# Moving the spare max-score buffer from the scores bank to a paired FFN bank, and widening the steps that use it

A Trainium2 kernel in raw Bass, reviewed for correctness before it was run.

## The reference

~~~python
import numpy as np
import jax
import jax.numpy as jnp
def _softmax(x, axis=-1):
    return jax.nn.softmax(x, axis=axis)
def _gelu(x):
    return jax.nn.gelu(x, approximate=True)
def _silu(x):
    return jax.nn.silu(x)
def _sigmoid(x):
    return jax.nn.sigmoid(x)
def _layernorm(x, axis=-1, eps=1e-05):
    m = jnp.mean(x, axis=axis, keepdims=True)
    v = jnp.var(x, axis=axis, keepdims=True)
    return (x - m) / jnp.sqrt(v + eps)
def _scatter_add(tgt, idx, src, axis=0):
    return tgt.at[idx].add(src)
def _segment_sum(src, seg, n):
    return jax.ops.segment_sum(src, seg, n)
kernel_name = 'mk_flamingo_gated_d1_seqx_r8_15deea'
def setup_inputs(seed: int=0):
    np.random.seed(seed)
    _w = jnp.asarray
    def _rec_inputs():
        import jax
        import jax.numpy as jnp
        _rk = jax.random.key(seed)
        x = -0.0002928 + 1 * jax.random.normal(jax.random.fold_in(_rk, 1), (8, 256, 128), jnp.float32)
        _lenS = 256 - jax.random.randint(jax.random.fold_in(_rk, 7), (8,), 0, max(1, 256 // 4) + 1, jnp.int32)
        _lenS2 = 512 - jax.random.randint(jax.random.fold_in(_rk, 8), (8,), 0, max(1, 512 // 4) + 1, jnp.int32)
        _ctx_1024P = jax.random.normal(jax.random.fold_in(_rk, 11), (8, 16, 128), jnp.float32)
        _ctx_1024c = jax.random.dirichlet(jax.random.fold_in(_rk, 511), 0.3 * jnp.ones((16,), jnp.float32), (8, 512))
        _ctx_1024t = jnp.einsum('bsk,bkd->bsd', _ctx_1024c, _ctx_1024P)
        _ctx_1024t = _ctx_1024t * jax.lax.rsqrt(jnp.mean(jnp.square(_ctx_1024t)) + 1e-12) * 0.953939
        ctx_1024 = -1.39393e-06 + 0.999914 * (_ctx_1024t + 0.3 * jax.random.normal(jax.random.fold_in(_rk, 611), (8, 512, 128), jnp.float32))
        _validS = jnp.arange(256)[None, :] < _lenS[:, None]
        _validS2 = jnp.arange(512)[None, :] < _lenS2[:, None]
        _causal = jnp.tril(jnp.ones((256, 256), dtype=bool))
        mask_BxSxS2_bf0 = jnp.logical_not(jnp.ones((8, 256, 512), dtype=bool))
        _g = jax.random.normal(jax.random.fold_in(_rk, 9001), (2, 1), jnp.float32)
        _g = jnp.sign(_g) * jnp.maximum(jnp.abs(_g), 1.0) + (_g == 0) * 1.0
        g_xattn = _g[0]
        g_ffn = _g[1]
        return (x, ctx_1024, mask_BxSxS2_bf0, g_xattn, g_ffn)
    x, ctx_1024, mask_BxSxS2_bf0, g_xattn, g_ffn = _rec_inputs()
    def _L0_xattn_setup():
        import jax, jax.numpy as jnp
        import numpy as np
        D_MODEL = 128
        NUM_HEADS = 16
        D_K = D_MODEL // NUM_HEADS
        def _split_heads(x):
            B, S, _ = x.shape
            return x.reshape(B, S, NUM_HEADS, D_K).transpose(0, 2, 1, 3)
        key = jax.random.key(seed)
        ks = jax.random.split(key, 8)
        B, S = (2, 256)
        scale = 1.0 / np.sqrt(D_MODEL)
        return {'query': jax.random.normal(ks[0], (B, S, D_MODEL), jnp.float32), 'key': jax.random.normal(ks[1], (B, S, D_MODEL), jnp.float32), 'value': jax.random.normal(ks[2], (B, S, D_MODEL), jnp.float32), 'mask': jnp.zeros((B, S, S), dtype=bool), 'W_Q': jax.random.normal(ks[3], (D_MODEL, D_MODEL), jnp.float32) * scale, 'W_K': jax.random.normal(ks[4], (D_MODEL, D_MODEL), jnp.float32) * scale, 'W_V': jax.random.normal(ks[5], (D_MODEL, D_MODEL), jnp.float32) * scale, 'W_O': jax.random.normal(ks[6], (D_MODEL, D_MODEL), jnp.float32) * scale}
    _L0_xattn_all = _L0_xattn_setup()
    _L0_xattn_in = {k: v for k, v in _L0_xattn_all.items() if k in ('W_Q', 'W_K', 'W_V', 'W_O')}
    del _L0_xattn_all
    def _L0_ffn_setup():
        import jax, jax.numpy as jnp
        import numpy as np
        NUM_EXPERTS = 8
        TOP_K = 2
        key = jax.random.key(seed)
        ks = jax.random.split(key, 6)
        B, S, D, H, E = (4, 128, 128, 256, NUM_EXPERTS)
        x = jax.random.normal(ks[0], (B, S, D), dtype=jnp.float32)
        Wg = jax.random.normal(ks[1], (D, E), dtype=jnp.float32) * 0.02
        W1 = jax.random.normal(ks[2], (E, D, H), dtype=jnp.float32) * 0.02
        b1 = jax.random.normal(ks[3], (E, H), dtype=jnp.float32) * 0.02
        W2 = jax.random.normal(ks[4], (E, H, D), dtype=jnp.float32) * 0.02
        b2 = jax.random.normal(ks[5], (E, D), dtype=jnp.float32) * 0.02
        return {'x': x, 'Wg': Wg, 'W1': W1, 'b1': b1, 'W2': W2, 'b2': b2}
    _L0_ffn_all = _L0_ffn_setup()
    _L0_ffn_in = {k: v for k, v in _L0_ffn_all.items() if k in ('Wg', 'W1', 'b1', 'W2', 'b2')}
    del _L0_ffn_all
    return {'x': x, 'ctx_1024': ctx_1024, 'mask_BxSxS2_bf0': mask_BxSxS2_bf0, 'g_xattn': g_xattn, 'g_ffn': g_ffn, 'L0_xattn_W_Q': _L0_xattn_in['W_Q'], 'L0_xattn_W_K': _L0_xattn_in['W_K'], 'L0_xattn_W_V': _L0_xattn_in['W_V'], 'L0_xattn_W_O': _L0_xattn_in['W_O'], 'L0_ffn_Wg': _L0_ffn_in['Wg'], 'L0_ffn_W1': _L0_ffn_in['W1'], 'L0_ffn_b1': _L0_ffn_in['b1'], 'L0_ffn_W2': _L0_ffn_in['W2'], 'L0_ffn_b2': _L0_ffn_in['b2']}
def reference(x, ctx_1024, mask_BxSxS2_bf0, g_xattn, g_ffn, L0_xattn_W_Q, L0_xattn_W_K, L0_xattn_W_V, L0_xattn_W_O, L0_ffn_Wg, L0_ffn_W1, L0_ffn_b1, L0_ffn_W2, L0_ffn_b2):
    import jax
    import jax.numpy as jnp
    def _L0_xattn_ref(query, key, value, mask, W_Q, W_K, W_V, W_O):
        import jax, jax.numpy as jnp
        import numpy as np
        D_MODEL = 128
        NUM_HEADS = 16
        D_K = D_MODEL // NUM_HEADS
        def _split_heads(x):
            B, S, _ = x.shape
            return x.reshape(B, S, NUM_HEADS, D_K).transpose(0, 2, 1, 3)
        Q = _split_heads(jnp.einsum('bsd,ed->bse', query, W_Q))
        K = _split_heads(jnp.einsum('bsd,ed->bse', key, W_K))
        V = _split_heads(jnp.einsum('bsd,ed->bse', value, W_V))
        scores = jnp.einsum('bhqd,bhkd->bhqk', Q, K) / jnp.sqrt(jnp.float32(D_K))
        m = mask[:, None, :, :]
        scores = jnp.where(m, -jnp.inf, scores)
        attn = jax.nn.softmax(scores, axis=-1)
        attn = jnp.where(jnp.isnan(attn), 0.0, attn)
        out = jnp.einsum('bhqk,bhkd->bhqd', attn, V)
        B, H, S, _ = out.shape
        out = out.transpose(0, 2, 1, 3).reshape(B, S, D_MODEL)
        return jnp.einsum('bsd,ed->bse', out, W_O)
    def _L0_ffn_ref(x, Wg, W1, b1, W2, b2):
        import jax, jax.numpy as jnp
        import numpy as np
        NUM_EXPERTS = 8
        TOP_K = 2
        B, S, D = x.shape
        E, _, H = W1.shape
        OUT = W2.shape[2]
        xm = x.reshape(-1, D)
        logits = xm @ Wg
        probs = jax.nn.softmax(logits, axis=-1)
        topk_p, topk_i = jax.lax.top_k(probs, TOP_K)
        flat_e = topk_i.reshape(-1)
        flat_p = topk_p.reshape(-1)
        order = jnp.argsort(flat_e)
        tok_idx = order // TOP_K
        e_sorted = flat_e[order]
        p_sorted = flat_p[order]
        xs = xm[tok_idx]
        y = jnp.zeros((xs.shape[0], OUT), dtype=xs.dtype)
        for e in range(E):
            h = jax.nn.relu(xs @ W1[e] + b1[e])
            ye = h @ W2[e] + b2[e]
            m = (e_sorted == e)[:, None].astype(xs.dtype)
            y = y + m * ye
        y = y * p_sorted[:, None]
        out = jnp.zeros((B * S, OUT), dtype=y.dtype).at[tok_idx].add(y)
        return out.reshape(B, S, OUT)
    x = x + jnp.tanh(g_xattn[0]) * _L0_xattn_ref(_layernorm(x, axis=-1), ctx_1024, ctx_1024, mask_BxSxS2_bf0, L0_xattn_W_Q, L0_xattn_W_K, L0_xattn_W_V, L0_xattn_W_O)
    x = x + jnp.tanh(g_ffn[0]) * _L0_ffn_ref(_layernorm(x, axis=-1), L0_ffn_Wg, L0_ffn_W1, L0_ffn_b1, L0_ffn_W2, L0_ffn_b2)
    return x
_drawn_inputs = setup_inputs
def setup_inputs(seed=0):
    import zlib
    import numpy as np
    out = dict(_drawn_inputs(seed))
    spreads = {}
    factors = {'L0_ffn_Wg': 5.845,
     'L0_ffn_W1': 6.698,
     'L0_ffn_b1': 8.0,
     'L0_ffn_W2': 5.54,
     'L0_ffn_b2': 8.0}
    for name, (base, spread) in spreads.items():
        noise = np.random.default_rng([zlib.crc32(name.encode()), seed]).standard_normal(out[name].shape)
        drawn = base * np.exp(spread * noise) if base else spread * noise
        out[name] = jnp.asarray(drawn.astype(out[name].dtype))
    for name, factor in factors.items():
        out[name] = (out[name] * factor).astype(out[name].dtype)
    return out
~~~

## The kernel before

This version passed the check below.

Parts that the change does not touch are left out, as marked.

~~~python
from contextlib import ExitStack
import concourse.bass as bass
from concourse import mybir
F32 = mybir.dt.float32
BF16 = mybir.dt.bfloat16
U8 = mybir.dt.uint8
U32 = mybir.dt.uint32
I32 = mybir.dt.int32
ALU = mybir.AluOpType
ACT = mybir.ActivationFunctionType
AX_X = mybir.AxisListType.X
P = 128
B = 8
S = 256
S2 = 512
D = 128
H = 16
DK = D // H
QT = S // P
KC = S2 // P
PAIRS = H // 2
E = 8
HC = 2
VW = 32
UNITS = 2 * PAIRS
GROUPS = 4
SCALE = 1.0 / float(DK) ** 0.5
EPS = 1e-5
MASKED = -1e30
TWO_ONES = 1.0 + 0x3F80 * 2.0 ** -23
LOWEST = -1e29
Q_RUNS = [(0, 3, 1), (0, 2, 1), (0, 1, 1)]
K_RUNS = [(0, 1, 3), (1, 1, 2), (2, 1, 1)]
TERMS = 6
QK_ROWS = TERMS * DK
M_ROWS = 2
SCRATCH_DMAS = 2 * len(Q_RUNS)
STACK_DMAS = 2 * 2
MAX_DMAS = 2
HALF = PAIRS // 2
MX_UNITS = [(i, qt) for i in range(PAIRS) for qt in range(QT)]
HIDDEN_SLOTS = {11 + 2 * x: x for x in range(3)}
LATER_HIDDEN_SLOTS = {2 * x - 5: x for x in range(3, E)}
OUT_SLOTS = {14: 0}
LATER_OUT_SLOTS = {2 * x - 2: x for x in range(1, E)}
ADD_SLOTS = {4 * p + 1: p for p in range(E // 2)}
ROUTE_STEPS = 9
class Batch:
    def __init__(self, r, off):
        self.n = 2 * r + off
        self.turn = r + off // 2
        self.par = off % 2
        self.first = isinstance(self.n, int) and self.n == 0
        self.early = isinstance(self.n, int) and self.n < 2
    def tiles(self):
# ... lines 56 to 63 left out
def later_steps(engine, step):
    def at(r, off):
        return tuple(Batch(r, off + k) if not isinstance(r, int) or 0 <= off + k < B else None for k in (2, 1, 0, -1, -2))
    for s in (-1, 0, 1):
        step(*at(0, s))
# ... lines 69 to 73 left out
def build(nc, x, ctxT, mask, gates, wqT, wkT, wvT, woT, wg, w1, b1, w2, b2, eye, out):
    with ExitStack() as stack:
        def sb(name, shape, dt):
            return stack.enter_context(nc.sbuf_tensor(name, shape, dt))
        def sem(name):
            return stack.enter_context(nc.semaphore(name))
# ... lines 80 to 120 left out
        den = sb("den", [P, 16], F32)
        rden = sb("rden", [P, 16], F32)
        att_n = sb("att_n", [P, QT, D], F32)
        att_nT = sb("att_nT", [P, S], F32)
        h_sb = sb("h_sb", [P, 4, HC, S], F32)
        acc = [sb(f"acc{p}", [P, QT, D], F32) for p in range(2)]
        logit_top = sb("logit_top", [P, QT, 8], F32)
        logit_d = sb("logit_d", [P, QT, E], F32)
        expert_e = sb("expert_e", [P, QT, E], F32)
        expert_sum = sb("expert_sum", [P, QT], F32)
        expert_inv = sb("expert_inv", [P, QT], F32)
        expert_p = sb("expert_p", [P, QT, E], F32)
        top_p = sb("top_p", [P, QT, 8], F32)
        top_i = sb("top_i", [P, QT, 8], U32)
        top_f = sb("top_f", [P, QT, 2], F32)
        is_top = sb("is_top", [P, 2, QT, E], F32)
        chosen = sb("chosen", [P, QT, E], F32)
        expert_no = sb("expert_no", [P, QT, E], F32)
        route_w = [sb(f"route_w{p}", [P, QT, E], F32) for p in range(2)]
        route_wT = sb("route_wT", [E, S], F32)
        any_col = sb("any_col", [P, 1], F32)
        any_row = sb("any_row", [1, 1], F32)
        any_flag = sb("any_flag", [1, 1], I32)
        bank = [stack.enter_context(nc.psum_tensor(f"bank{i}", [P, 512], F32)) for i in range(4, 8)]
        st_bank = stack.enter_context(nc.psum_tensor("st_bank", [P, 2, 512], F32))
        mx_bank = stack.enter_context(nc.psum_tensor("mx_bank", [P, 2, 512], F32))
        av_bank, h_bank, y_bank, misc = bank
        k_scratch = nc.dram_tensor("k_scratch", [2, 2, TERMS * DK, PAIRS, S2], BF16, kind="Internal").ap()
        q_scratch = nc.dram_tensor("q_scratch", [2, 2, TERMS * DK, PAIRS, S], BF16, kind="Internal").ap()
        max_scratch = nc.dram_tensor("max_scratch", [2, 2, M_ROWS * 2 * HALF, S], BF16, kind="Internal").ap()
        x_in = sem("x_in")
        x_rest_in = sem("x_rest_in")
        w_in = sem("w_in")
        mask_in = sem("mask_in")
        ffn_in = sem("ffn_in")
        batch_mask_in = [sem(f"batch_mask_in{p}") for p in range(2)]
        ctx_in = [sem(f"ctx_in{p}") for p in range(2)]
        max_scratch_out = sem("max_scratch_out")
        q_scratch_out = sem("q_scratch_out")
        k_scratch_out = sem("k_scratch_out")
        stack_in = [[sem(f"stack_in{p}_{half}") for half in range(2)] for p in range(2)]
        neg_max_in = [[sem(f"neg_max_in{p}_{half}") for half in range(2)] for p in range(2)]
        out_done = sem("out_done")
        stack_ones = sem("stack_ones")
        v_filled = sem("v_filled")
        numbers_set = sem("numbers_set")
        eye_b_set = sem("eye_b_set")
        half_set = sem("half_set")
        gates_set = sem("gates_set")
        any_col_set = sem("any_col_set")
# ... lines 171 to 189 left out
        mx_mm = sem("mx_mm")
        mx_read = sem("mx_read")
        neg_max_step = sem("neg_max_step")
        neg_max_mm = sem("neg_max_mm")
# ... lines 194 to 224 left out
        out_ready = sem("out_ready")
        block = stack.enter_context(nc.Block())
        @block.sync
        def _(sp):
            x_tiles = x.rearrange("b (t p) d -> p (b t) d", p=P)
            mask_tiles = mask.rearrange("b (t p) k -> p (b t) k", p=P)
            def load_ctx(n):
                if not n.early:
                    hold(sp, v_mm, count(n, 1, -1))
                sp.dma_start(ctx_sb[n.par][:, :], ctxT[bass.ds(n.n, 1)].rearrange("b d k -> d (b k)")
                             ).then_inc(ctx_in[n.par], 16)
            def load_mask(n):
                if not n.early:
                    hold(sp, maskb_ready, count(n, 1, -1))
                sp.dma_start(mask_sb[n.par][:, :, :], mask_tiles[:, n.tiles(), :]).then_inc(batch_mask_in[n.par], 16)
# ... lines 240 to 247 left out
            def write_scratch(p):
                for parts, scratch, _, runs, high, low, written in jobs:
                    hold(sp, high, count(p, 1, 1))
                    hold(sp, low, count(p, 2, 2))
                    if not p.early:
                        hold(sp, stack_in[p.par][1], 16 * STACK_DMAS * p.turn)
                    for j in range(2):
# ... lines 255 to 263 left out
            def read_stacks(p, half):
                if p.early:
                    sp.wait_ge(stack_ones, 2)
                else:
                    hold(sp, st_mm, count(p, 2 * UNITS, -4 * UNITS + UNITS * (half + 1)))
                pairs = slice(half * HALF, (half + 1) * HALF)
                for _, scratch, rows, _, _, _, written in jobs:
# ... lines 271 to 274 left out
            def max_rows(a, half):
                hold(sp, neg_maxT_ready, count(a, 2, half + 1))
                if not a.early:
                    hold(sp, neg_max_in[a.par][half], 16 * MAX_DMAS * a.turn)
                sp.dma_start(max_scratch[a.par, half], neg_maxT[:, :]).then_inc(max_scratch_out, 16)
# ... lines 280 to 312 left out
        def _(gp):
# ... lines 314 to 323 left out
            def low_parts(a, parts, rest, rest_ready, low_ready, written):
                gp.wait_ge(rest_ready, count(a, 1, 1))
                if not a.first:
                    hold(gp, written, count(a, 16 * SCRATCH_DMAS, 0))
                gp.tensor_scalar(parts[:, 1, :], rest[:, :], 1.0, 1.0, ALU.mult, ALU.mult).then_inc(low_ready, 1)
# ... lines 329 to 333 left out
            def mask_bias(a):
                if not a.early:
                    gp.wait_ge(st_mm, count(a, 2 * UNITS, -2 * UNITS))
                hold(gp, batch_mask_in[a.par], 16 * (a.turn + 1))
                gp.tensor_scalar(maskb[a.par][:, :, :], mask_sb[a.par][:, :, :], MASKED, 1.0, ALU.mult, ALU.mult
                                 ).then_inc(maskb_ready, 1)
            def step(p, a, b, c, d):
                if p:
                    rstd(p, ln1_step, rstd1, rstd1_ready)
                if p and p.first:
                    constants()
                if a:
# ... lines 346 to 355 left out
        def _(pe):
            def transpose_x(p, b):
                pe.wait_ge(xn_ready, count(p, 1, 1))
                if p.first:
                    pe.wait_ge(w_in, 64)
                if b:
                    pe.wait_ge(neg_maxT_ready, count(b, 2, 2))
                for t in range(QT):
                    mm = pe.transpose(misc[:, t * P:(t + 1) * P], xn[:, t, :], eye_f[:, :])
                mm.then_inc(xnT_mm, 1)
            def project_q(p):
                pe.wait_ge(xnT_ready, count(p, 1, 1))
                pe.matmul(misc[:, 0:S], wq_sb[:, :], xnT[:, :], start=True, stop=True).then_inc(q_mm, 1)
            def project_k(p, c):
                pe.wait_ge(ctx_in[p.par], 16 * (p.turn + 1))
                pe.wait_ge(q_rest_ready, count(p, 1, 1))
                if c:
                    pe.wait_ge(att_n_ready, count(c, 2, 2))
                pe.matmul(misc[:, :], wk_sb[:, :], ctx_sb[p.par][:, :], start=True, stop=True).then_inc(k_mm, 1)
            def project_v(a, p, c):
                if c:
                    pe.wait_ge(att_nT_ready, count(c, 1, 1))
                elif p:
                    pe.wait_ge(k_rest_ready, count(p, 1, 1))
                for ch in range(KC):
                    mm = pe.matmul(misc[:, ch * P:(ch + 1) * P], ctx_sb[a.par][:, ch * P:(ch + 1) * P], wv_sb[:, :],
                                   start=True, stop=True)
                mm.then_inc(v_mm, 1)
            def max_scores(a, v, masked, spare):
                i, qt = MX_UNITS[v]
                if v % (UNITS // 2) == 0:
                    pe.wait_ge(stack_in[a.par][v // (UNITS // 2)], 16 * STACK_DMAS * (a.turn + 1))
                if v == 0:
                    if masked:
                        pe.wait_ge(eye_b_set, 1)
                        pe.wait_ge(maskb_ready, count(a, 1, 1))
                target = st_bank if spare and v % 2 else mx_bank
                if spare:
                    if v >= 2:
                        pe.wait_ge(mx_read, count(a, UNITS, v - 1))
                else:
                    pe.wait_ge(mx_read, count(a, UNITS, v))
                for j in range(2):
                    r0 = 64 * j
                    mm = pe.matmul(target[:, j, :], q_stack[a.par][r0:r0 + QK_ROWS, i, qt * P:(qt + 1) * P],
                                   k_stack[a.par][r0:r0 + QK_ROWS, i, :], start=True, stop=not masked)
                if masked:
                    for j in range(2):
                        mm = pe.matmul(target[:, j, :], eye_b[:, :], maskb[a.par][:, qt, :], start=False, stop=True)
                mm.then_inc(mx_mm, 1)
            def transpose_max(n, half, c, d):
                pe.wait_ge(neg_max_step, count(n, 6, 3 * (half + 1)))
                if half == 0:
                    pe.wait_ge(eye_b_set, 1)
                    if c:
                        pe.wait_ge(x2_ready, count(c, 1, 1))
                    else:
                        pe.wait_ge(v_ready, count(n, 1, 1))
                elif d:
                    pe.wait_ge(acc_set, count(d, 1, 1))
                elif c:
                    pe.wait_ge(att_n_ready, count(c, 2, 1))
                out_t = misc[:, :].bitcast(BF16)
                for t in range(QT):
                    mm = pe.transpose(out_t[0:M_ROWS * 2 * HALF, t * P:(t + 1) * P],
                                      neg_max_parts[:, t, :, :].rearrange("p m h -> p (m h)"), eye_b[:, :])
                mm.then_inc(neg_max_mm, 1)
            def scores(b, u, masked):
                i, half = divmod(u, 2)
                if u % (UNITS // 2) == 0:
                    pe.wait_ge(neg_max_in[b.par][u // (UNITS // 2)], 16 * MAX_DMAS * (b.turn + 1))
                if b.first and u == 0:
                    pe.wait_ge(mx_read, UNITS)
                else:
                    pe.wait_ge(probs_ready, count(b, 2 * UNITS, 2 * u))
                for cc in range(2):
                    for j in range(2):
                        r0, ch = 64 * j, 2 * half + cc
                        rows = QK_ROWS + M_ROWS
                        mm = pe.matmul(st_bank[:, j, cc * S:(cc + 1) * S],
                                       k_stack[b.par][r0:r0 + rows, i, ch * P:(ch + 1) * P],
                                       q_stack[b.par][r0:r0 + rows, i, :], start=True, stop=True, skip_group_check=masked)
                        if masked:
                            for t in range(QT):
                                mm = pe.matmul(st_bank[:, j, cc * S + t * P:cc * S + (t + 1) * P],
                                               maskb[b.par][:, t, ch * P:(ch + 1) * P], eye_b[:, :],
                                               start=False, stop=True, skip_group_check=True)
                        if cc == 1:
                            mm.then_inc(st_mm, 1)
            def values(b, g, ch):
                if ch == 0:
                    pe.wait_ge(probs_ready, count(b, 2 * UNITS, 8 * (g + 1)))
                    if g == 0:
                        pe.wait_ge(v_ready, count(b, 1, 1))
                    if g % 2 == 0 and not (b.first and g == 0):
                        pe.wait_ge(att_ready, count(b, 2, g // 2))
                for jj in range(4):
                    unit = 2 * (jj // 2) + ch // 2
                    cc = ch % 2
                    mm = pe.matmul(av_bank[VW * jj:VW * (jj + 1), (g % 2) * S:(g % 2 + 1) * S],
                                   v_sb[b.par][:, ch, 4 * g + jj, :],
                                   probs[:, g % 2, unit, jj % 2, cc * S:(cc + 1) * S],
# ... lines 458 to 460 left out
            def transpose_heads(n, hh, p, a, b, c, d):
                pe.wait_ge(att_ready, count(n, 2, hh + 1))
                if hh == 1:
# ... lines 464 to 467 left out
                    elif d:
                        pe.wait_ge(acc_set, count(d, 1, 1))
                else:
                    if c:
                        pe.wait_ge(logits_read, count(c, 1, 1))
                    elif a:
                        pe.wait_ge(neg_maxT_ready, count(a, 2, 1))
                for t in range(QT):
                    for gl in range(2):
                        k = 2 * t + gl
                        mm = pe.transpose(misc[:, k * P:(k + 1) * P], att_sb[:, gl, t * P:(t + 1) * P], eye_f[:, :])
                mm.then_inc(attT_mm, 1)
            def transpose_normed(c, p):
# ... lines 481 to 483 left out
                for t in range(QT):
                    mm = pe.transpose(misc[:, t * P:(t + 1) * P], att_n[:, t, :], eye_f[:, :])
                mm.then_inc(att_nT_mm, 1)
            def project_out(c, a):
                pe.wait_ge(att_nT_ready, count(c, 1, 1))
                if c.first:
                    pe.wait_ge(ffn_in, 16 * 7)
                if a:
                    pe.wait_ge(v_ready, count(a, 1, 1))
                for t in range(QT):
                    mm = pe.matmul(misc[:, t * P:(t + 1) * P], att_nT[:, t * P:(t + 1) * P], wo_sb[:, :],
                                   start=True, stop=True)
                mm.then_inc(proj_mm, 1)
            def transpose_x2(c, a):
# ... lines 498 to 500 left out
                for t in range(QT):
                    mm = pe.transpose(misc[:, t * P:(t + 1) * P], xn2[:, t, :], eye_f[:, :])
                mm.then_inc(xn2T_mm, 1)
            def gate(c):
                pe.wait_ge(xn2T_ready, count(c, 1, 1))
                for t in range(QT):
                    mm = pe.matmul(misc[:, t * E:(t + 1) * E], xn2T[c.par][:, t * P:(t + 1) * P], wg_sb[:, :],
                                   start=True, stop=True)
                mm.then_inc(logits_mm, 1)
            def transpose_route(c, b):
                pe.wait_ge(route_ready, count(c, 1, 1))
                if b:
                    pe.wait_ge(att_n_ready, count(b, 2, 1))
                for t in range(QT):
                    mm = pe.transpose(misc[0:E, t * P:(t + 1) * P], route_w[c.par][:, t, :], eye_f[:, :])
                mm.then_inc(routeT_mm, 1)
            def bias2(c):
                pe.wait_ge(routeT_ready, count(c, 1, 1))
                for t in range(QT):
                    mm = pe.matmul(misc[:, t * P:(t + 1) * P], route_wT[:, t * P:(t + 1) * P], b2_sb[:, :],
                                   start=True, stop=True)
                mm.then_inc(b2_mm, 1)
            def hidden(n, x_, spare):
                if x_ == 0:
                    pe.wait_ge(xn2T_ready, count(n, 1, 1))
                if spare:
                    bank_x = mx_bank[:, x_ % 2, :]
                    pe.wait_ge(mx_read, B * UNITS)
                    pe.wait_ge(h_ready, count(n, 2 * E, 2 * x_ - 2))
                else:
                    bank_x = h_bank[:, :]
                    if not (n.first and x_ == 0):
                        pe.wait_ge(h_ready, count(n, 2 * E, 2 * x_))
                for ch in range(HC):
                    mm = pe.matmul(bank_x[:, ch * S:(ch + 1) * S], w1_sb[:, x_, ch * P:(ch + 1) * P],
                                   xn2T[n.par][:, :], start=True, stop=True)
                mm.then_inc(h_mm, 1)
            def expert_out(n, x_):
                pe.wait_ge(h_ready, count(n, 2 * E, 2 * x_ + 2))
                el = x_ % 2
                if el == 0 and not (n.first and x_ == 0):
                    pe.wait_ge(acc_step, count(n, 2 * E, 2 * x_))
                for t in range(QT):
                    k = 2 * el + t
                    for ch in range(HC):
                        mm = pe.matmul(y_bank[:, k * P:(k + 1) * P], h_sb[:, x_ % 4, ch, t * P:(t + 1) * P],
                                       w2_sb[:, x_, ch, :], start=(ch == 0), stop=(ch == HC - 1))
                mm.then_inc(y_mm, 1)
            def step_of(masked):
                def step(p, a, b, c, d):
                    for slot in range(UNITS):
                        if b:
                            scores(b, slot, masked)
                        if a:
                            max_scores(a, slot, masked, spare=not b)
                        if slot < 4 and c:
                            values(c, 3, slot)
                        if slot >= 4 and b:
                            values(b, slot // 4 - 1, slot % 4)
                        if c and slot in HIDDEN_SLOTS:
                            hidden(c, HIDDEN_SLOTS[slot], spare=not a)
                        if d and slot in LATER_HIDDEN_SLOTS:
                            hidden(d, LATER_HIDDEN_SLOTS[slot], spare=not a)
                        if c and slot in OUT_SLOTS:
                            expert_out(c, OUT_SLOTS[slot])
                        if d and slot in LATER_OUT_SLOTS:
                            expert_out(d, LATER_OUT_SLOTS[slot])
                        if b and slot == 0:
                            transpose_max(b, 1, c, d)
                        if p and slot == 1:
                            transpose_x(p, b)
                        if p and slot == 3:
                            project_q(p)
                        if c and slot == 4:
                            transpose_heads(c, 1, p, a, b, None, d)
                        if p and slot == 5:
                            project_k(p, c)
                        if c and slot == 6:
# ... lines 579 to 598 left out
            pe.wait_ge(k_rest_ready, 1)
            pe.transpose(misc[0:1, 0:P], any_col[:, :], eye_f[:, :]).then_inc(any_mm, 1)
            pe.wait_ge(any_flag_set, 1)
            any_masked = pe.value_load(any_flag[0:1, 0:1])
# ... lines 603 to 607 left out
        def _(act):
            act.wait_ge(ffn_in, 16)
            act.activation(gate_t[:, :], gates_sb[:, :], ACT.Tanh).then_inc(gates_set, 1)
            def copy_xnT(a):
                act.wait_ge(xnT_mm, count(a, 1, 1))
                act.copy(xnT[:, :], misc[:, 0:S]).then_inc(xnT_ready, 1)
            def high_part(a, mm, written, parts, width, ready):
                act.wait_ge(mm, count(a, 1, 1))
                if not a.first:
                    act.wait_ge(written, count(a, 16 * SCRATCH_DMAS, 0))
                act.copy(parts[:, 0, :], misc[:, 0:width]).then_inc(ready, 1)
            def copy_v(a):
                act.wait_ge(v_mm, count(a, 1, 1))
                if a.first:
                    act.wait_ge(v_filled, 4)
                if not a.early:
                    act.wait_ge(av_mm, count(a, 4, -4))
                act.copy(v_sb[a.par][:, :, :, 0:DK].rearrange("p c h d -> p (c h) d"),
                         misc[:, :].rearrange("p (c d) -> p c d", d=DK)).then_inc(v_ready, 1)
            def exps(b, u):
                g = u // 4
                for j in range(2):
                    act.wait_ge(st_mm, count(b, 2 * UNITS, 2 * u + j + 1))
                    if j == 0 and u % 4 == 0 and not (b.first and g < 2):
                        act.wait_ge(av_mm, count(b, 4, g - 1))
                    act.activation(probs[:, g % 2, u % 4, j, :], st_bank[:, j, :], ACT.Exp, scale=SCALE
                                   ).then_inc(probs_ready, 1)
            def copy_heads(b, hh):
                act.wait_ge(av_mm, count(b, 4, 2 * hh + 2))
                if not (b.first and hh == 0):
                    act.wait_ge(attT_mm, count(b, 2, hh))
                act.copy(att_sb[:, :, :].rearrange("p g s -> p (g s)"), av_bank[:, :]).then_inc(att_ready, 1)
            def copy_normed(c):
                act.wait_ge(att_nT_mm, count(c, 1, 1))
                act.copy(att_nT[:, :], misc[:, 0:S]).then_inc(att_nT_ready, 1)
            def copy_x2T(c):
                act.wait_ge(xn2T_mm, count(c, 1, 1))
                act.copy(xn2T[c.par][:, :], misc[:, 0:S]).then_inc(xn2T_ready, 1)
            def route_exp(c):
                act.wait_ge(logits_read, count(c, 1, 1))
                act.activation(expert_e[:, :, :], logit_d[:, :, :], ACT.Exp).then_inc(expert_e_ready, 1)
            def copy_routeT(c):
                act.wait_ge(routeT_mm, count(c, 1, 1))
                act.copy(route_wT[:, :], misc[0:E, 0:S]).then_inc(routeT_ready, 1)
            def set_acc(c):
                act.wait_ge(b2_mm, count(c, 1, 1))
                act.copy(acc[c.par][:, :, :].rearrange("p t d -> p (t d)"), misc[:, 0:S]).then_inc(acc_set, 1)
            def relu(n, x_, spare):
                bank_x = mx_bank[:, x_ % 2, :] if spare else h_bank[:, :]
                if not (n.first and x_ < 4):
                    act.wait_ge(y_mm, count(n, E, x_ - 3))
                act.wait_ge(h_mm, count(n, E, x_ + 1))
                for ch in range(HC):
                    act.activation(h_sb[:, x_ % 4, ch, :], bank_x[:, ch * S:(ch + 1) * S], ACT.Relu,
                                   bias=b1_sb[:, x_, ch:ch + 1]).then_inc(h_ready, 1)
            def step(p, a, b, c, d):
                for slot in range(UNITS):
                    if b:
                        exps(b, slot)
                    if c and slot == 3:
                        copy_heads(c, 1)
                    if b and slot == 11:
                        copy_heads(b, 0)
                    if c and slot in HIDDEN_SLOTS:
                        relu(c, HIDDEN_SLOTS[slot], spare=not a)
                    if d and slot in LATER_HIDDEN_SLOTS:
                        relu(d, LATER_HIDDEN_SLOTS[slot], spare=not a)
                    if p and slot == 1:
                        copy_xnT(p)
                    if p and slot == 3:
                        high_part(p, q_mm, q_scratch_out, q_parts, S, q1_ready)
                    if p and slot == 5:
# ... lines 680 to 696 left out
        def _(dve):
            def statistics(n, step_sem):
                for t in range(QT):
                    dve.bn_stats(ln_stats[:, t, :], x_all[:, bass.ds(2 * n.n + t, 1), :].rearrange("p t d -> p (t d)")
                                 ).then_inc(step_sem, 1)
                hold(dve, step_sem, count(n, 5, 2))
                for t in range(QT):
                    dve.bn_aggr(ln_mv[:, t, :], ln_stats[:, t, :]).then_inc(step_sem, 1)
                dve.wait_ge(step_sem, count(n, 5, 4))
                dve.tensor_scalar(var_eps[:, :], ln_mv[:, :, 1], EPS, None, ALU.add).then_inc(step_sem, 1)
            def layernorm(n, rstd_ready, rstd, dst, dst_free, ready):
                dve.wait_ge(rstd_ready, count(n, 1, 1))
                if not n.first:
                    dve.wait_ge(dst_free, count(n, 1, 0))
                for t in range(QT):
                    ln = dve.tensor_scalar(dst[:, t, :], x_all[:, bass.ds(2 * n.n + t, 1), :].rearrange("p t d -> p (t d)"),
                                           ln_mv[:, t, 0:1], rstd[:, t:t + 1], ALU.subtract, ALU.mult)
                ln.then_inc(ready, 1)
            def rest(a, high, parts, dst, width, low, ready):
                dve.wait_ge(high, count(a, 1, 1))
                if not a.first:
                    dve.wait_ge(low, count(a, 2, 0))
                dve.tensor_tensor(dst[:, :], misc[:, 0:width], parts[:, 0, :], ALU.subtract).then_inc(ready, 1)
            def reduce_max(a, v, spare):
                i, qt = MX_UNITS[v]
                source = st_bank if spare and v % 2 else mx_bank
                dve.wait_ge(mx_mm, count(a, UNITS, v + 1))
                dve.tensor_reduce(row_max[:, qt, :, i], source[:, :, :], AX_X, ALU.max).then_inc(mx_read, 1)
            def negate_max(a, half):
                dve.wait_ge(mx_read, count(a, UNITS, UNITS // 2 * (half + 1)))
                pairs = slice(half * HALF, (half + 1) * HALF)
                dve.tensor_scalar(neg_max[:, :, :, :], row_max[:, :, :, pairs], LOWEST, -1.0, ALU.max, ALU.mult
                                  ).then_inc(neg_max_step, 1)
                dve.wait_ge(neg_max_step, count(a, 6, 3 * half + 1))
                if not (a.first and half == 0):
                    dve.wait_ge(neg_max_mm, count(a, 2, half))
                src = neg_max[:, :, :, :].rearrange("p t j i -> p t (j i)")
                dve.tensor_copy(neg_max_parts[:, :, 0, :], src).then_inc(neg_max_step, 1)
                dve.wait_ge(neg_max_step, count(a, 6, 3 * half + 2))
                dve.tensor_tensor(neg_max_parts[:, :, 1, :], src, neg_max_parts[:, :, 0, :], ALU.subtract
                                  ).then_inc(neg_max_step, 1)
            def copy_maxT(n, half):
                dve.wait_ge(neg_max_mm, count(n, 2, half + 1))
                if not (n.first and half == 0):
                    dve.wait_ge(max_scratch_out, count(n, 32, 16 * half))
                dve.tensor_copy(neg_maxT[:, :], misc[:, :].bitcast(BF16)[0:M_ROWS * 2 * HALF, 0:S]
                                ).then_inc(neg_maxT_ready, 1)
            def normalise(b, hh):
                dve.wait_ge(attT_mm, count(b, 2, hh + 1))
                heads = misc[:, :].rearrange("p (k w) -> p k w", w=VW)
                dve.tensor_scalar(den[:, :], heads[:, :, DK], 1e-30, None, ALU.max).then_inc(den_step, 1)
                dve.wait_ge(den_step, count(b, 4, 2 * hh + 1))
                dve.reciprocal(rden[:, :], den[:, :]).then_inc(den_step, 1)
                dve.wait_ge(den_step, count(b, 4, 2 * hh + 2))
                if hh == 0 and not b.first:
                    dve.wait_ge(att_nT_mm, count(b, 1, 0))
                half = H // 2
                dve.tensor_tensor(
                    att_n[:, :, hh * 64:(hh + 1) * 64].rearrange("p t (h d) -> p t h d", d=DK),
                    misc[:, :].rearrange("p (t h w) -> p t h w", t=QT, h=half)[:, :, :, 0:DK],
                    rden[:, :].rearrange("p (t h) -> p t h", t=QT).unsqueeze(3).to_broadcast([P, QT, half, DK]),
                    ALU.mult).then_inc(att_n_ready, 1)
            def residual(c):
                dve.wait_ge(proj_mm, count(c, 1, 1))
                if c.first:
                    dve.wait_ge(gates_set, 1)
                xt = x_all[:, c.tiles(), :]
                dve.scalar_tensor_tensor(out=xt, in0=misc[:, 0:S].rearrange("p (t d) -> p t d", t=QT),
                                         scalar=gate_t[:, 0:1], in1=xt, op0=ALU.mult, op1=ALU.add).then_inc(x2_ready, 1)
                hold(dve, x2_ready, count(c, 1, 1))
            def logits(c):
                hold(dve, logits_mm, count(c, 1, 1))
                lg = misc[:, 0:QT * E].rearrange("p (t e) -> p t e", t=QT)
                for t in range(QT):
                    dve.max(logit_top[:, t, :], lg[:, t, :]).then_inc(logits_step, 1)
# ... lines 772 to 807 left out
            def add_experts(c, p):
                dve.wait_ge(y_mm, count(c, E, 2 * p + 2))
                for el in range(2):
                    x_ = 2 * p + el
                    if x_ == 0:
                        dve.wait_ge(acc_set, count(c, 1, 1))
                        dve.wait_ge(route_ready, count(c, 1, 1))
                    else:
                        dve.wait_ge(acc_step, count(c, 2 * E, 2 * x_))
                    for t in range(QT):
                        k = 2 * el + t
                        dve.scalar_tensor_tensor(out=acc[c.par][:, t, :], in0=y_bank[:, k * P:(k + 1) * P],
                                                 scalar=route_w[c.par][:, t, x_:x_ + 1], in1=acc[c.par][:, t, :],
                                                 op0=ALU.mult, op1=ALU.add).then_inc(acc_step, 1)
            def finish(d):
                dve.wait_ge(acc_step, count(d, 2 * E, 2 * E))
                xt = x_all[:, d.tiles(), :]
                dve.scalar_tensor_tensor(out=xt, in0=acc[d.par][:, :, :], scalar=gate_t[:, 1:2], in1=xt,
                                         op0=ALU.mult, op1=ALU.add).then_inc(out_ready, 1)
            def step(p, a, b, c, d):
                for slot in range(UNITS):
                    if p and slot == 0:
                        statistics(p, ln1_step)
                    if p and slot == 1:
                        layernorm(p, rstd1_ready, rstd1, xn, xnT_mm, xn_ready)
                    if p and p.first and slot == 1:
                        for q in range(2):
                            dve.memset(v_sb[q][:, :, :, :], 0.0).then_inc(v_filled, 1)
                        dve.wait_ge(v_filled, 2)
                        for q in range(2):
                            dve.memset(v_sb[q][:, :, :, DK:DK + 1], 1.0).then_inc(v_filled, 1)
                    if a:
                        reduce_max(a, slot, spare=not b)
                    if b and slot == 0:
                        copy_maxT(b, 1)
                    if d and slot in ADD_SLOTS:
                        add_experts(d, ADD_SLOTS[slot])
                    if p and slot == 3:
                        rest(p, q1_ready, q_parts, q_rest, S, q_low_ready, q_rest_ready)
                    if c and slot == 4:
                        normalise(c, 1)
                    if p and slot == 5:
                        rest(p, k1_ready, k_parts, k_rest, S2, k_low_ready, k_rest_ready)
                    if a and slot == 7:
                        negate_max(a, 0)
                    if c and slot == 8:
                        residual(c)
                        statistics(c, ln2_step)
                    if a and slot == 9:
                        copy_maxT(a, 0)
                    if c and slot == 9:
                        layernorm(c, rstd2_ready, rstd2, xn2, xn2T_mm, xn2_ready)
                    if c and slot == 11:
                        logits(c)
                    if b and slot == 12:
                        normalise(b, 0)
# ... lines 864 to 876 left out
            dve.wait_ge(any_mm, 1)
            dve.tensor_reduce(any_row[:, :], misc[0:1, 0:P], AX_X, ALU.max).then_inc(any_row_set, 1)
            dve.wait_ge(any_row_set, 1)
            dve.tensor_scalar(any_flag[:, :], any_row[:, :], 1.0, None, ALU.min).then_inc(any_flag_set, 1)
# ... lines 881 to 883 left out
def kernel(x, ctx_1024, mask_BxSxS2_bf0, g_xattn, g_ffn, L0_xattn_W_Q, L0_xattn_W_K, L0_xattn_W_V, L0_xattn_W_O,
# ... lines 885 to 908 left out
    args = {name: nc.dram_tensor(f"in_{name}", a.shape, mybir.dt.from_np(a.dtype), kind="ExternalInput").ap()
            for name, a in arrays.items()}
    result = nc.dram_tensor("out_0", (B, S, D), F32, kind="ExternalOutput").ap()
# ... lines 912 to 915 left out
~~~

## The change

The max-score pass fills PSUM pairs that VectorE then reduces, and with one pair the two engines alternate. The change joins the hidden and expert-output banks into `ffn_bank`. That pair is idle until the first batch reaches its FFN, so it becomes the second max-score buffer whenever there is no `c`, which gives two steps of double buffering instead of one. Since `st_bank` no longer holds max scores, the wait of the first `scores` call on all of batch 0's reductions is dropped.

~~~diff
--- before.py
+++ after.py
@@ -140,12 +140,14 @@
         route_wT = sb("route_wT", [E, S], F32)
         any_col = sb("any_col", [P, 1], F32)
         any_row = sb("any_row", [1, 1], F32)
         any_flag = sb("any_flag", [1, 1], I32)
-        bank = [stack.enter_context(nc.psum_tensor(f"bank{i}", [P, 512], F32)) for i in range(4, 8)]
+        bank = [stack.enter_context(nc.psum_tensor(f"bank{i}", [P, 512], F32)) for i in (4, 7)]
         st_bank = stack.enter_context(nc.psum_tensor("st_bank", [P, 2, 512], F32))
         mx_bank = stack.enter_context(nc.psum_tensor("mx_bank", [P, 2, 512], F32))
-        av_bank, h_bank, y_bank, misc = bank
+        ffn_bank = stack.enter_context(nc.psum_tensor("ffn_bank", [P, 2, 512], F32))
+        av_bank, misc = bank
+        h_bank, y_bank = ffn_bank[:, 0, :], ffn_bank[:, 1, :]
         k_scratch = nc.dram_tensor("k_scratch", [2, 2, TERMS * DK, PAIRS, S2], BF16, kind="Internal").ap()
         q_scratch = nc.dram_tensor("q_scratch", [2, 2, TERMS * DK, PAIRS, S], BF16, kind="Internal").ap()
         max_scratch = nc.dram_tensor("max_scratch", [2, 2, M_ROWS * 2 * HALF, S], BF16, kind="Internal").ap()
         x_in = sem("x_in")
@@ -388,9 +390,9 @@
                 if v == 0:
                     if masked:
                         pe.wait_ge(eye_b_set, 1)
                         pe.wait_ge(maskb_ready, count(a, 1, 1))
-                target = st_bank if spare and v % 2 else mx_bank
+                target = ffn_bank if spare and v % 2 else mx_bank
                 if spare:
                     if v >= 2:
                         pe.wait_ge(mx_read, count(a, UNITS, v - 1))
                 else:
@@ -423,11 +425,9 @@
             def scores(b, u, masked):
                 i, half = divmod(u, 2)
                 if u % (UNITS // 2) == 0:
                     pe.wait_ge(neg_max_in[b.par][u // (UNITS // 2)], 16 * MAX_DMAS * (b.turn + 1))
-                if b.first and u == 0:
-                    pe.wait_ge(mx_read, UNITS)
-                else:
+                if not (b.first and u == 0):
                     pe.wait_ge(probs_ready, count(b, 2 * UNITS, 2 * u))
                 for cc in range(2):
                     for j in range(2):
                         r0, ch = 64 * j, 2 * half + cc
@@ -527,9 +527,9 @@
                     bank_x = mx_bank[:, x_ % 2, :]
                     pe.wait_ge(mx_read, B * UNITS)
                     pe.wait_ge(h_ready, count(n, 2 * E, 2 * x_ - 2))
                 else:
-                    bank_x = h_bank[:, :]
+                    bank_x = h_bank
                     if not (n.first and x_ == 0):
                         pe.wait_ge(h_ready, count(n, 2 * E, 2 * x_))
                 for ch in range(HC):
                     mm = pe.matmul(bank_x[:, ch * S:(ch + 1) * S], w1_sb[:, x_, ch * P:(ch + 1) * P],
@@ -551,9 +551,9 @@
                     for slot in range(UNITS):
                         if b:
                             scores(b, slot, masked)
                         if a:
-                            max_scores(a, slot, masked, spare=not b)
+                            max_scores(a, slot, masked, spare=not c)
                         if slot < 4 and c:
                             values(c, 3, slot)
                         if slot >= 4 and b:
                             values(b, slot // 4 - 1, slot % 4)
@@ -652,9 +652,9 @@
             def set_acc(c):
                 act.wait_ge(b2_mm, count(c, 1, 1))
                 act.copy(acc[c.par][:, :, :].rearrange("p t d -> p (t d)"), misc[:, 0:S]).then_inc(acc_set, 1)
             def relu(n, x_, spare):
-                bank_x = mx_bank[:, x_ % 2, :] if spare else h_bank[:, :]
+                bank_x = mx_bank[:, x_ % 2, :] if spare else h_bank
                 if not (n.first and x_ < 4):
                     act.wait_ge(y_mm, count(n, E, x_ - 3))
                 act.wait_ge(h_mm, count(n, E, x_ + 1))
                 for ch in range(HC):
@@ -718,9 +718,9 @@
                     dve.wait_ge(low, count(a, 2, 0))
                 dve.tensor_tensor(dst[:, :], misc[:, 0:width], parts[:, 0, :], ALU.subtract).then_inc(ready, 1)
             def reduce_max(a, v, spare):
                 i, qt = MX_UNITS[v]
-                source = st_bank if spare and v % 2 else mx_bank
+                source = ffn_bank if spare and v % 2 else mx_bank
                 dve.wait_ge(mx_mm, count(a, UNITS, v + 1))
                 dve.tensor_reduce(row_max[:, qt, :, i], source[:, :, :], AX_X, ALU.max).then_inc(mx_read, 1)
             def negate_max(a, half):
                 dve.wait_ge(mx_read, count(a, UNITS, UNITS // 2 * (half + 1)))
@@ -836,9 +836,9 @@
                         dve.wait_ge(v_filled, 2)
                         for q in range(2):
                             dve.memset(v_sb[q][:, :, :, DK:DK + 1], 1.0).then_inc(v_filled, 1)
                     if a:
-                        reduce_max(a, slot, spare=not b)
+                        reduce_max(a, slot, spare=not c)
                     if b and slot == 0:
                         copy_maxT(b, 1)
                     if d and slot in ADD_SLOTS:
                         add_experts(d, ADD_SLOTS[slot])
~~~

## The check

The check is the build for the chip, then a run in the instruction-level simulator with its race detector on. The run must end, and the outputs must be finite and agree with the reference within bounds. The ways it can end:

A. it passes
B. a data race: two accesses to the same memory (SBUF, PSUM or DRAM) that nothing orders, a PSUM bank conflict among them
C. a semaphore race: a wait that different increments can meet, or an increment or clear that is not ordered with a wait and can change what the wait sees
D. deadlock or hang: instructions wait on each other for ever, whether the build finds the cycle, the simulator stops, or the run times out
E. NaN or inf turns up in an output or on the way
F. wrong values: finite, but they differ from the reference by more than the check allows
G. a read of memory that was never written or still holds another tile's data, or an access out of bounds
H. the build refuses the kernel: no space, an operand or instruction that the hardware rules do not allow, or a check of the builder such as low-precision accumulation
I. the chip stops the program with an error

## The review, before the run

**Which steps change.** `at(0, s)` gives p=s+2, a=s+1, b=s, c=s-1, d=s-2. The old `spare=not b` held only at s=-1 (a=0). The new `spare=not c` holds at s=-1 (a=0) and s=0 (a=1, b=0). PE and DVE use the same condition, so unit v goes to the same pair on both sides. From s=1 on, c exists and every unit uses `mx_bank`.

**`mx_bank` between batch 0 and batch 1 (least trusted).** The spare branch waits only under `if v >= 2:`, on `mx_read >= 16a + v - 1`. Skipping v=0 and v=1 was right while the only spare batch was 0, which found both pairs unused. Batch 1 now takes the same branch, with batch 0's last units still in the pairs.
- Unit 14 of batch 0 is in `mx_bank`, and its read raises `mx_read` to 15. Unit 15 is in `ffn_bank`, and its read raises it to 16.
- The last `mx_read` wait on PE in batch 0 is at v=15, for 14. It covers units 0 to 13 only.
- At s=0 slot 0, PE runs `scores(b=0, 0)` and then `max_scores(a=1, 0)`, which writes `mx_bank` with `start=True`. The old code waited here twice: `pe.wait_ge(mx_read, UNITS)` in `scores`, now removed, and the non-spare wait for count(1, 16, 0) = 16, now bypassed.

With `masked` false, the remaining waits before that write do not help.
- `neg_max_in[0][0]` comes from `copy_maxT(0, 0)` at DVE slot 9, which stands behind `reduce_max(0, 9)` and so behind only ten reads.
- `stack_in[1][0]` comes from batch 1's projections, produced at DVE slots 3 and 5. It cannot rest on the second-half maximum, because DVE runs `copy_maxT(b, 1)` after `reduce_max(1, 0)`, and that would have deadlocked the passing version.
- `transpose_max(b, 1)` waits on `neg_max_step` 6, which would imply all sixteen reads, but it stands after `max_scores` in the slot.

So with `masked` false DVE's `tensor_reduce` of unit 14 and PE's matmul for unit 0 of batch 1 touch both banks of `mx_bank` with nothing ordering them. They can overlap in time: PE is released at 14 reads, as DVE starts a 1024-column reduction, and has only unit 15 and one `scores` group ahead of the write if its DMAs have landed. The Trainium skill's PSUM page says hardware does not arbitrate such an access but raises a collision error.

**`ffn_bank` at batch 1, v=1.** This also has no `mx_read` wait. However, `transpose_max(0, 1)` in slot 0 has already waited on `neg_max_step` 6, behind DVE's wait for 16 reads. Safe.

**Batch 1, v>=2.** The wait for 16+v-1 covers the read of unit v-2 in the same pair. Safe.

**Handover to the FFN.** Batch 2 is not spare, and its v=0 waits for `mx_read` 32. `hidden(0, 0)` comes at slot 11 of that step, after it, so `h_bank` is free. `expert_out(0, 0)` at slot 14 follows likewise, so `y_bank` is free.

**`st_bank`.** No max scores land there now. The first `scores` call is its first use in this pipeline, so dropping the wait is right for that bank alone.

**Space and shapes.** PSUM holds 1+1+2+2+2 = 8 banks, as before. `h_bank` and `y_bank` are [128, 512] views, sliced again as `mx_bank[:, x_ % 2, :]` already was. Each matmul stays in one bank.

**Counts and deadlock.** `mx_mm` and `mx_read` still rise once per unit. Waits became weaker and none was added, so no new cycle appears.

**`row_max`.** Only DVE writes and reads it, and `negate_max` waits for its own first step before going on. Unchanged.

**Numerics and initialisation.** The arithmetic is unchanged, and each target is written before it is reduced. Wrong maxima could follow from the overlap, but the race detector should speak first.

Chances: A 6%, B 86%, C 2%, D 1%, E 1%, F 2%, G 1%, H 1%, I 0%.

Forecast: B

## The result

The version failed with a data race.

~~~text
PsumBankConflict: PSUM bank conflict (core 0): PE WRITE(mx_bank) and the earlier DVE READ(mx_bank) both use PSUM bank 4, partitions 0-31, and nothing orders them: the earlier instruction is DVE instruction #44 and engine PE is only synchronized with DVE instructions through #43. Two engines may not access one 2048-byte PSUM bank within the same 32-partition quadrant at the same time, reads included and whether or not their bytes overlap (here partitions 0-127 on DVE and 0-127 on PE): the bank is one single-ported RAM per partition and the hardware does not arbitrate. On trn2 the NEFF runs to completion and NRT reports TRAINIUM_NC_ERROR_TYPE_PSUM_COLLISION (NRT_EXEC_COMPLETED_WITH_ERR, code 1004), a colliding read can return corrupted data and a colliding Activation or DVE write is mostly dropped; measured for every pairing of a PE write, an Activation read or write and a DVE read or write in one block, clean across quadrants and across banks. Order the two with a semaphore wait, or put them on different banks. (neuron-cc's scheduler fences such pairs, in a pass concourse does not run; Tile serializes the accesses to each PSUM bank.)
Prior Instruction I-7302 : DVE TensorReduce wait:S[mx_mm]>=15 out=[dt.float32@row_max_set+7:[[32, 128], [8, 2]]] in=[dt.float32@mx_bank_set:[[1024, 128], [512, 2], [1, 512]]] op=AluOpType.max axis=AxisListType.X  update:S[mx_read]++1
Current Instruction I-4065 :  PE Matmult wait:S[stack_in1_0]>=64 out=[dt.float32@mx_bank_set:[[1024, 128], [1, 512]]] in=[dt.bfloat16@k_stack1_set:[[4096, 48], [1, 512]], dt.bfloat16@q_stack1_set:[[2048, 48], [1, 128]]] start_tensor_calc=True stop_tensor_calc=True tile_size=(64, 128) tile_position=(0, 0) 
~~~

## The repair

A later version passed the same check. Against the failing version:

~~~diff
--- before.py
+++ after.py
@@ -387,19 +387,19 @@
                 i, qt = MX_UNITS[v]
                 if v % (UNITS // 2) == 0:
                     pe.wait_ge(stack_in[a.par][v // (UNITS // 2)], 16 * STACK_DMAS * (a.turn + 1))
                 if v == 0:
                     if masked:
                         pe.wait_ge(eye_b_set, 1)
                         pe.wait_ge(maskb_ready, count(a, 1, 1))
                 target = ffn_bank if spare and v % 2 else mx_bank
                 if spare:
-                    if v >= 2:
+                    if not (a.first and v < 2):
                         pe.wait_ge(mx_read, count(a, UNITS, v - 1))
                 else:
                     pe.wait_ge(mx_read, count(a, UNITS, v))
                 for j in range(2):
                     r0 = 64 * j
                     mm = pe.matmul(target[:, j, :], q_stack[a.par][r0:r0 + QK_ROWS, i, qt * P:(qt + 1) * P],
                                    k_stack[a.par][r0:r0 + QK_ROWS, i, :], start=True, stop=not masked)
                 if masked:
                     for j in range(2):
~~~

## Why

**Fault.** Two waits that kept batch 1's first max scores off `mx_bank` disappeared together.

In the passing version, the step with b=0 and a=1 started on PE with `scores(b, slot, masked)`. For the first batch at u=0 this ran `pe.wait_ge(mx_read, UNITS)`, a wait for 16. `max_scores` for batch 1 then took the non-spare branch, `pe.wait_ge(mx_read, count(a, UNITS, v))`. At v=0 that is again 16. Either wait alone covered all of batch 0's reductions.

The change removed the first wait, since `st_bank` no longer held max scores. It also turned `spare=not b` into `spare=not c`. In this step b is batch 0 and c is absent, so batch 1 becomes spare and reaches `if v >= 2:`. Units 0 and 1 then have no `mx_read` wait. That was right for batch 0, which finds both pairs unused, but not for unit 0 of batch 1.

**The message, matched.**
- The DVE instruction waits for `mx_mm` at 15, and `reduce_max` waits for v+1 in batch 0, so v=14. Its output `row_max_set+7` agrees, since `MX_UNITS[14]` is (7, 0). Its source is `mx_bank`, since 14 is even. Its increment brings `mx_read` to 15.
- The PE instruction waits for `stack_in1_0` at 64. That is `16 * STACK_DMAS * (a.turn + 1)` with `STACK_DMAS` 4 and turn 0, on parity 1: `max_scores` for batch 1, v=0. Tile position (0, 0) and bank 4 make it the j=0 matmul into the first half of `mx_bank`.
- PE's last `mx_read` wait in batch 0 is at v=15, for 14, which covers the reads of units 0 to 13. The read of unit 14 is the first one not covered. The message says the same: PE is synchronised through DVE instruction #43, and the read is #44. Whether #43 is itself unit 13's reduction depends on lines left out.

**Repair.** The single changed line is `if not (a.first and v < 2):`. Only batch 0 now skips the wait. For batch 1:
- v=0 waits for 16 − 1 = 15, which the read of unit 14 raises. That is exactly the last reader of `mx_bank`, so this removes the reported conflict.
- v=1 waits for 16, the read of unit 15 from `ffn_bank`. The printed code already ordered that pair. `transpose_max(b, 1, c, d)` stands in slot 0 after `max_scores` and waits for `neg_max_step` 6, and `negate_max` takes its last three steps only after 16 reads. The v=1 wait is therefore a direct guarantee where a chain existed.

This is a real ordering, not a silenced check. The write cannot issue until the reduction has completed. The later version passed the same check.

`count` itself is left out. The printed waits fit `per * n + extra`.

**Not part of the fault.** The joined `ffn_bank`, the `h_bank` and `y_bank` views and the switch of target from `st_bank` all stay in the repaired version.

Restoring `pe.wait_ge(mx_read, UNITS)` in `scores` should also order the write, but it would stall PE on unit 15 as well. Not run.

**Not settled.** The printed output is one conflict and no values, so it does not show whether the values would have come out wrong, or how long the two accesses would overlap.

## On a chip

Yes, if the two accesses overlap in time: the Trainium skill's PSUM page says the hardware does not arbitrate a TensorE write against a VectorE read of one bank and quadrant, raises `PSUM_COLLISION` (status 1004), and mostly gives the reader wrong data. Wrong data here would enter batch 0's row maxima. Whether the DMA waits in front of the write would keep the two apart in practice is not shown, since nothing was run on a chip.

## The review in hindsight

The review was right, and it named both instructions: the read of unit 14 of batch 0 and the write of unit 0 of batch 1. The deciding step was to list which batches the new condition makes spare ("The new `spare=not c` holds at s=-1 (a=0) and s=0 (a=1, b=0)") and then to ask whether `if v >= 2:` still held for the added one. It also saw that the wait removed from `scores` had been covering `mx_bank` besides `st_bank`.

One step was looser than it reads. It said `stack_in[1][0]` "cannot rest on the second-half maximum" because that would have deadlocked the passing version. The argument rules out a dependence on `copy_maxT(b, 1)`, but not one on an earlier point such as `negate_max(0, 1)` or the read of unit 14 itself. The DMA queue's step order is left out above, so the printed lines alone do not close that. The message does, since PE was synchronised only through #43.

## What to carry to other kernels

When a condition that selects a buffering scheme is widened to more steps, check every exemption inside that branch: a skipped first wait needs a trip that finds the buffers unused, or some other ordering behind their last reader. Before deleting a wait because its buffer moved, list what else the same semaphore value was ordering further down that engine's stream. Two waits may each look redundant because the other exists, so judge their removal together. In PSUM, count the last read of each bank pair against the last wait its next writer has passed.
